# A change to a kernel

A Trainium2 kernel in raw Bass. Each change is traced through the code before it is run; then its result is given, and at the end why.

## The inputs

From the reference program:

~~~python
kernel_name = 'mk_seq_postln_d1_jaxref_r8_7f47a7'
~~~

The reference program's inputs, by name, type and shape:

~~~text
L0_attn_x_BSE: float32 [4, 1024, 128]
L0_attn_w_q: float32 [128, 16, 64]
L0_attn_w_k: float32 [128, 16, 64]
L0_attn_w_v: float32 [128, 16, 64]
L0_attn_w_o: float32 [128, 16, 64]
L0_ffn_W_exp: float32 [128, 512]
L0_ffn_b_exp: float32 [512]
L0_ffn_up_weights: float32 [9, 256, 2, 2]
L0_ffn_up_bias: float32 [512]
L0_ffn_down_weights: float32 [9, 256, 2, 2]
L0_ffn_W_con: float32 [512, 128]
L0_ffn_b_con: float32 [128]
L0_ffn_down_bias: float32 [128]
~~~

## The kernel

This version passes the check below. Parts that the changes do not touch are left out, as marked.

~~~python
from contextlib import ExitStack
import concourse.bass as bass
from concourse import mybir
from concourse.alu_op_type import AluOpType as ALU
ACT = mybir.ActivationFunctionType
F32 = mybir.dt.float32
F32R = mybir.dt.float32r
AX_X = mybir.AxisListType.X
P = 128
B, S, D = 4, 1024, 128
H, K = 16, 64
PAIRS = H // 2
UNITS = B * PAIRS
TILES = S // P
CH = 512
CHUNKS = S // CH
TPC = CH // P
HID = 512
# ... lines 19 to 25 stand in the diff
STEPS = [(qc, kt) for qc in range(CHUNKS) for kt in range(TPC * (qc + 1))]
NS = len(STEPS)
START = [max(0, kt * P - qc * CH) for qc, kt in STEPS]
DIAG = [kt >= TPC * qc for qc, kt in STEPS]
# ... lines 30 to 36 stand in the diff
    return sum(DIAG[:s])
def adds_until(s):
# ... lines 39 to 45 stand in the diff
MAXES += [("max", ((h, qt, 0),)) for qt in range(2, TPC) for h in range(2)]
CHUNK0_MAXES = len(MAXES)
MAXES += [("max", ((0, TPC, 1), (1, TPC, 1)))]
MAXES += [("max", ((h, qt, part),)) for qt in range(TPC, TILES) for part in range(2) for h in range(2)
          if (qt, part) != (TPC, 1)]
# ... lines 51 to 70 stand in the diff
STAGE_UNIT = [1 + 5 * n // 3 for n in range(2 * STAGES + 1)]
COMPOSE = {}
for n in range(2 * STAGES):
    for part in range(3):
        unit = STAGE_UNIT[n] + (part == 2 and STAGE_UNIT[n + 1] > STAGE_UNIT[n] + 1)
        COMPOSE.setdefault((unit, COMPOSE_AFTER[0 if unit > STAGE_UNIT[n] else part]), []).append(3 * n + part)
# ... lines 77 to 91 stand in the diff
            missing = u + 1 >= UNITS
        else:
# ... lines 94 to 101 stand in the diff
PREFETCH = [("proj", 0, 0), ("v", 0), ("proj", 1, 0), ("proj", 0, 1), ("v", 1), ("proj", 1, 1)] + MAXES + [("mt",), ("proj", 0, 0)]
SCHEDULE, NUMBER, n = [], {}, len(PREFETCH)
for u in range(UNITS):
    SCHEDULE.append([])
    for s, place, f in unit_fillers(u):
        SCHEDULE[u].append((s, place, f, n))
        NUMBER[u, f] = n
# ... lines 109 to 116 stand in the diff
assert 2 * NS % NSC == 0 and LAST_PROJ in PREFETCH
def butterfly_op(eng, y, sides, w, stage, rows, part):
    s, width = 2 ** stage, y.shape[-1]
    pairs = y.rearrange("p (n i s) -> p n s i", i=2, s=s)
    w = w.rearrange("p (n s o i) -> p n s o i", s=s, o=2, i=2)
    terms = [w[:, :, :, :, i] if rows else w[:, :, :, i, :] for i in range(2)]
# ... lines 123 to 130 left out
def post_norm_layer(nc, x, w_q, w_k, w_v, w_o, W_exp, b_exp, up_w, up_b, down_w, W_con, b_con, down_b, out):
    ctx = ExitStack()
    with ctx:
        def sb(name, shape, dt=F32):
            return ctx.enter_context(nc.sbuf_tensor(name, shape, dt))
        def sem(name):
            return ctx.enter_context(nc.semaphore(name))
        X = sb("X", [P, B * TILES, D])
        XTH = sb("XTH", [P, 2 * S], F32R)
# ... lines 140 to 152 stand in the diff
        WSV = sb("WSV", [P, 2, 2 * P], F32R)
        CMASK = sb("CMASK", [P, CH])
# ... lines 155 to 163 stand in the diff
        MV = sb("MV", [P, B * TILES, 2])
        BS = sb("BS", [P, TPC, 6])
        RSTD = sb("RSTD", [P, B * TILES])
        HALF = sb("HALF", [P, B * TILES])
        W1 = sb("W1", [P, HID])
        SW = sb("SW", [P, 2 * HID])
# ... lines 170 to 191 stand in the diff
        in_x, in_w = [sem("in_x0"), sem("in_x1")], sem("in_w")
        in_exp, in_wo, in_con, in_b, in_bc = sem("in_exp"), sem("in_wo"), sem("in_con"), sem("in_b"), sem("in_bc")
        in_rows, blocks_done, brow_in = sem("in_rows"), sem("blocks_done"), sem("brow_in")
        stage_in, composed = sem("stage_in"), sem("composed")
        consts_set = sem("consts_set")
        rows_set, ones_rows_set, bc_made = sem("rows_set"), sem("ones_rows_set"), sem("bc_made")
# ... lines 198 to 201 left out
        half_set, eps_added = sem("half_set"), sem("eps_added")
        brow_made, rstd_made, w2_made, w2_copied = sem("brow_made"), sem("rstd_made"), sem("w2_made"), sem("w2_copied")
        weights_hi, weights_lo = sem("weights_hi"), sem("weights_lo")
        v_weights_hi, v_weights_lo = sem("v_weights_hi"), sem("v_weights_lo")
        work_ready = sem("work_ready")
        work_free = [sem(f"work_free{i}") for i in range(NWORK)]
        qk_hi = sem("qk_hi")
        dup_landed = [sem("dup_landed0"), sem("dup_landed1")]
        sums_out, sums_landed, recip_made = sem("sums_out"), sem("sums_landed"), sem("recip_made")
        recip_landed, inverse_landed = sem("recip_landed"), sem("inverse_landed")
        negm_made, nrow_made, m_landed = sem("negm_made"), sem("nrow_made"), sem("m_landed")
        scores_ready, exp_done, mask_done = sem("scores_ready"), sem("exp_done"), sem("mask_done")
        pv_done, add_done, o_free = sem("pv_done"), sem("add_done"), sem("o_free")
        h1_added, stats_made = sem("h1_added"), sem("stats_made")
        x1_made, x1t_made, x1t_copied = sem("x1_made"), sem("x1t_made"), sem("x1t_copied")
        hid_ready, gelu_done, y_ready, h2_made = sem("hid_ready"), sem("gelu_done"), sem("y_ready"), sem("h2_made")
        out_made, out_stored = sem("out_made"), sem("out_stored")
        EXP_CREDIT, PV_CREDIT, ADD_CREDIT, O_CREDIT = NSC, PRING, PRING + 2, 2
        LAY = [("x", g) for g in range(2 * CHUNKS)] + [("wo", g) for g in range(CHUNKS)] + [("con", 0)]
        def lays_after(n):
# ... lines 222 to 228 stand in the diff
            return u // PAIRS % 2 * S
        def v_units(u):
            return (u + 1, 4, 0) if u % 2 else (u, 2, TPC)
        def values(u, kt):
            return VLO[:, u % 4, kt, :] if kt < TPC else VHI[:, u % 2, kt - TPC, :]
# ... lines 234 to 239 stand in the diff
            return PR[:, (unit * NS + s) % PRING, :, 0:n]
        block = ctx.enter_context(nc.Block())
        @block.sync
        def _(sp):
            sp.dma_start(X[:, 0:TILES, :], x_tiles[:, 0:TILES, :]).then_inc(in_x[0], 16)
            for n, w in enumerate((w_q, w_k, w_v)):
                sp.dma_start(WQKV[:, n, :], w.rearrange("e h k -> e (h k)")).then_inc(in_w, 16)
            sp.dma_start(BLOCKS, b_exp.rearrange("(a n) -> a n", a=HT)).then_inc(in_b, 16)
            sp.dma_start(up_b_row, up_b.rearrange("(a n) -> a n", a=1)).then_inc(in_b, 16)
            sp.dma_start(W1[:, :], W_exp).then_inc(in_exp, 16)
            def stage_weights(n):
                if n > 0:
                    sp.wait_ge(composed, 3 * n)
                w, st = (up_w, n) if n < STAGES else (down_w, 2 * STAGES - 1 - n)
                src = w[st:st + 1].rearrange("a k i o -> a (k i o)").broadcast_to([P, 2 * HID])
                sp.dma_start(SW[:, :], src).then_inc(stage_in, 16)
            for st in range(STAGES):
                w = up_w[st:st + 1].rearrange("s k i o -> s (k i o)")
                if st < BLOCK_STAGES:
                    sp.dma_start(inner_w[st], w.rearrange("s (a n) -> (s a) n", a=HT)).then_inc(in_rows, 16)
                else:
                    sp.dma_start(outer_w[st - BLOCK_STAGES], w).then_inc(in_rows, 16)
            sp.dma_start(X[:, TILES:, :], x_tiles[:, TILES:, :]).then_inc(in_x[1], 16)
            def copies(unit):
                par = unit % 2
                A, Bh = slice(0, K), slice(K, P)
                for c in range(CHUNKS):
                    cols = slice(c * CH, (c + 1) * CH)
                    sp.wait_ge(qk_hi, (unit * 2 * CHUNKS + (2 * c + 1)))
# ... lines 269 to 271 left out
                    sp.wait_ge(qk_hi, (unit * 2 * CHUNKS + (2 * c + 2)))
                    for h, half in ((0, A), (1, Bh)):
                        sp.dma_start(KH1[half, par, h, cols].bitcast(F32), KHL[half, par, h, cols].bitcast(F32))\
                            .then_inc(dup_landed[c], 16)
            def rows(unit):
                par = unit % 2
                sp.wait_ge(nrow_made, (unit + 1))
                for h in range(2):
# ... lines 280 to 295 stand in the diff
            sp.dma_start(BROW, BLOCKS).then_inc(brow_in, 16)
            sp.dma_start(wo_nat, w_o.rearrange("e h k -> e (h k)")).then_inc(in_wo, 16)
            sp.dma_start(wcon_nat, W_con.rearrange("(t p) d -> p t d", p=P)).then_inc(in_con, 16)
            sp.dma_start(BC[:, :], b_con.rearrange("(a n) -> a n", a=1).broadcast_to([P, D])).then_inc(in_bc, 16)
            sp.dma_start(down_row, down_b.rearrange("(a n) -> a n", a=1).broadcast_to([P, D])).then_inc(in_bc, 16)
            rows(0)
# ... lines 302 to 316 stand in the diff
            for g in range(B * CHUNKS):
                sp.wait_ge(out_made, (g + 1) * TPC)
                sp.dma_start(out_tiles[:, g * TPC:(g + 1) * TPC, :],
                             X[:, g * TPC:(g + 1) * TPC, :]).then_inc(out_stored, 16)
            sp.wait_ge(out_stored, 16 * B * CHUNKS)
        @block.gpsimd
        def _(pool):
            nc.gpsimd.memset(IDN[:], 0.0).then_inc(pool_self, 1)
            nc.gpsimd.memset(CMASK[:], 0.0).then_inc(pool_self, 1)
# ... lines 326 to 331 left out
            nc.gpsimd.memset(ONES[:], 1.0).then_inc(consts_set, 1)
            nc.gpsimd.memset(HALF[:], -0.5).then_inc(half_set, 1)
            pool.wait_ge(half_set, 1)
            nc.gpsimd.memset(KH1[K:P, :, 0, :].bitcast(F32), 1.0).then_inc(ones_rows_set, 1)
            pool.wait_ge(ones_rows_set, 1)
            nc.gpsimd.memset(KH1[0:K, :, 1, :].bitcast(F32), 1.0).then_inc(ones_rows_set, 1)
            pool.wait_ge(ones_rows_set, 2)
            pool.sem_inc(add_done, ADD_CREDIT)
            pool_n = 2
            pool.wait_ge(in_b, 32)
            pool.wait_ge(in_rows, 16 * STAGES)
            for st in range(STAGES):
                y, scratch, w = (BLOCKS, block_scratch, inner_w[st]) if st < BLOCK_STAGES else \
                    (BROW, row_scratch, outer_w[st - BLOCK_STAGES])
                if st == BLOCK_STAGES:
                    pool.sem_inc(blocks_done, 1)
                    pool.wait_ge(brow_in, 16)
                for part in range(3):
                    butterfly_op(nc.gpsimd, y, scratch, w, st, True, part).then_inc(pool_self, 1)
# ... lines 351 to 353 left out
            nc.gpsimd.tensor_tensor(BROW[:, :], BROW[:, :], up_b_row, ALU.add).then_inc(brow_made, 1)
            fill = nc.gpsimd.to_reg(0.0)
            def mask(unit, s):
                if not DIAG[s]:
                    return
                pool.wait_ge(exp_done, (unit * (2 * NS) + (2 * s + 2 + EXP_CREDIT)))
                pool.sem_inc(pool_passed, 1)
# ... lines 361 to 363 left out
            def add(unit, s):
                qc, kt = STEPS[s]
                if kt == 0:
                    return
                if DIAG[s]:
# ... lines 369 to 384 stand in the diff
                if n == 0:
                    pool.wait_ge(in_exp, 16)
                if n == 3 * STAGES:
                    pool.wait_ge(laid_copied, len(LAY))
                if part == 0:
                    pool.wait_ge(stage_in, 16 * (st + 1))
                if n > 0 and part != 1:
# ... lines 392 to 398 stand in the diff
                        add(u, s - 1)
# ... lines 400 to 417 stand in the diff
                deviation(g * TPC, (g + 1) * TPC)
        @block.tensor
        def _(pe):
# ... lines 421 to 439 left out
            def take_work(at):
                if at >= NWORK:
                    pe.wait_ge(work_free[at % NWORK], at // NWORK)
                return WORK[at % NWORK]
            def evacuated(at):
                pe.wait_ge(work_free[at % NWORK], (at // NWORK + 1))
            def filler(u, f, at):
                w = take_work(at)
                if f[0] == "proj":
                    _, n, c = f
# ... lines 450 to 456 left out
                elif f[0] == "v":
                    unit, _, tile = v_units(u)
                    if f[1] == 0:
                        pe.wait_ge(v_weights_lo, unit // 2 + 1)
                    for i in range(2):
                        lo = tokens_of(unit) + (tile + 2 * f[1] + i) * P
# ... lines 463 to 466 left out
                elif f[0] == "max":
# ... lines 468 to 475 left out
                    for h, qt, part in pieces:
                        lo, n = keys_of(part, qt)
                        t = nc.tensor.matmul(w[:, at_col:at_col + n], QH[:, nxt, h, qt * P:(qt + 1) * P],
                                             KHL[:, nxt, h, lo:lo + n], start=True, stop=True)
                        at_col += n
                elif f[0] == "mt":
                    pe.wait_ge(negm_made, u + 2)
                    t = nc.tensor.transpose(w[0:2 * TILES, 0:P], NEGM[:, :], IDN[:])
                elif f[0] == "lay":
# ... lines 485 to 506 stand in the diff
                par = unit % 2
                q0, n = qc * CH + START[s], CH - START[s]
                for h in range(2):
                    use = 2 * s + h
                    dst = SC[use % NSC][:, 0:n]
                    pe.wait_ge(exp_done, unit * 2 * NS + use + 1)
# ... lines 513 to 523 left out
            def pv(unit, s):
                qc, kt = STEPS[s]
                n = CH - START[s]
                if kt == 0:
                    pe.wait_ge(o_free, (unit * (CHUNKS) + (qc + 1)))
                if DIAG[s]:
                    pe.wait_ge(mask_done, (unit * (ND) + diags_until(s + 1)))
                else:
                    pe.wait_ge(exp_done, (unit * (2 * NS) + (2 * s + 2 + EXP_CREDIT)))
# ... lines 533 to 555 left out
            for i in range(HT):
                t = nc.tensor.matmul(lay_banks[len(LAY) % 4][:, i:i + 1], BROW[:, i * P:(i + 1) * P], ONES[0:1, 0:1],
                                     start=True, stop=True)
            t.then_inc(laid_made, 1)
            pe.wait_ge(ones_rows_set, 2)
            pe.wait_ge(laid_copied, len(LAY) + 1)
            for u in range(UNITS):
# ... lines 563 to 576 stand in the diff
                pe.wait_ge(x1t_copied, g + 1)
# ... lines 578 to 584 stand in the diff
                if g >= 2:
# ... lines 586 to 611 stand in the diff
        def _(act):
            def hi(dst, src):
                return nc.scalar.activation(dst, src, ACT.Copy)
            def stage_weights(unit):
                col = unit % PAIRS * P
                hi(WST[:, 0, :, :], WQKV[:, 0:2, col:col + P]).then_inc(weights_hi, 1)
            def stage_v_weights(unit):
                col = unit % PAIRS * P
                hi(WSV[:, 0, :], WQKV[:, 2, col:col + 2 * P]).then_inc(v_weights_hi, 1)
            nc.scalar.preload_act_table_set("natural_log_exp_and_others")
            def lay(n):
                act.wait_ge(laid_made, n + 1)
                hi(XTH[:, n * CH:(n + 1) * CH], lay_banks[n % 4]).then_inc(xt_hi, 1)
            for n in range(CHUNKS):
                lay(n)
            act.wait_ge(in_w, 48)
            stage_weights(0)
# ... lines 629 to 635 stand in the diff
                    _, n, c = f
                    nxt = (u + 1 + (f == EARLY)) % 2
                    cols = slice(c * CH, (c + 1) * CH)
                    T = QH if n == 0 else KHL
                    hi(T[0:K, nxt, 0, cols], w[0:K, :])
                    hi(T[K:P, nxt, 1, cols], w[K:P, :]).then_inc(qk_hi, 1)
                elif f[0] == "v":
                    unit, slots, tile = v_units(u)
                    if f[1] == 0 and u > 0:
                        act.wait_ge(pv_done, (u - u % 2) * NS + PV_CREDIT)
                    V = VHI if tile else VLO
                    dst = V[:, unit % slots:unit % slots + 2, 2 * f[1]:2 * f[1] + 2, :].rearrange("p u t k -> p t u k")
                    hi(dst, w[:, :].rearrange("p (t u k) -> p t u k", t=2, u=2)).then_inc(free, 1)
                elif f[0] == "lay":
# ... lines 650 to 660 stand in the diff
                n, use = CH - START[s], 2 * s + h
                act.wait_ge(scores_ready, (unit * (2 * NS) + (use + 1)))
                if h == 0:
                    before, back = (s - PRING, 0) if s >= PRING else (s - PRING + NS, -NA)
                    act.wait_ge(pv_done, (unit * (NS) + (s + 1 - PRING + PV_CREDIT)))
                    act.wait_ge(add_done, (unit * (NA) + (adds_reading(before) + back + ADD_CREDIT)))
                nc.scalar.activation(prob(unit, s)[:, h, :], SC[use % NSC][:, 0:n], ACT.Exp,
                                     scale=K ** -0.5).then_inc(exp_done, 1)
# ... lines 669 to 680 left out
            for u in range(UNITS):
                for s in range(NS):
                    exp(u, s, 0)
                    for place in range(3):
                        for f, n in fillers_at(u, s, place):
                            evacuate(u, f, n)
                            if f != LAST_PROJ or u + 2 < UNITS:
# ... lines 688 to 694 stand in the diff
                    if t_ == 0 and g > DOWN_LAG:
                        act.wait_ge(y_ready, g - DOWN_LAG)
                    nc.scalar.activation(G[g % (DOWN_LAG + 1)][:, t_, :], hid_banks[t_], ACT.Gelu,
                                         bias=BIAS1[:, t_:t_ + 1]).then_inc(gelu_done, 1)
        @block.vector
        def _(dve):
            links = [0]
            def link(op):
                links[0] += 1
                op.then_inc(dve_self, 1)
                dve.wait_ge(dve_self, links[0])
            def lo(dst, src, hi_part):
# ... lines 707 to 727 left out
            def stage_low(unit):
                col = unit % PAIRS * P
                dve.wait_ge(weights_hi, unit + 1)
                lo(WST[:, 1, :, :], WQKV[:, 0:2, col:col + P], WST[:, 0, :, :]).then_inc(weights_lo, 1)
            def stage_v_low(unit):
                col = unit % PAIRS * P
                dve.wait_ge(v_weights_hi, unit // 2 + 1)
                lo(WSV[:, 1, :], WQKV[:, 2, col:col + 2 * P], WSV[:, 0, :]).then_inc(v_weights_lo, 1)
# ... lines 736 to 739 left out
            def consume(u, f, at):
                w = WORK[at % NWORK]
                free = work_free[at % NWORK]
                if f[0] == "proj":
                    _, n, c = f
                    unit = u + 1 + (f == EARLY)
                    nxt = unit % 2
                    done = {(0, 0): 1, (1, 0): 2, (0, 1): 3, (1, 1): 4}[(n, c)]
                    dve.wait_ge(qk_hi, unit * 4 + done)
# ... lines 749 to 756 left out
                    op.then_inc(free, 1)
                elif f[0] == "max":
                    pieces = f[1]
                    dve.wait_ge(work_ready, at + 1)
                    at_col = 0
                    for h, qt, part in pieces:
                        _, n = keys_of(part, qt)
# ... lines 764 to 771 left out
                    op.then_inc(free, 1)
                    if f == MAXES[-1]:
                        dve.wait_ge(free, at // NWORK + 1)
                        nc.vector.tensor_reduce(NEGM[:, :], MP[:, :, :], AX_X, ALU.max,
                                                negate=True).then_inc(negm_made, 1)
                elif f[0] == "mt":
                    dve.wait_ge(work_ready, at + 1)
                    if u >= 0:
                        dve.wait_ge(m_landed, (u + 1) * 32)
                    nc.vector.tensor_copy(NROW[:, :], w[0:2 * TILES, 0:P]).then_inc(nrow_made, 1)
                    dve.wait_ge(nrow_made, u + 2)
                    dve.sem_inc(free, 1)
                elif f[0] == "lay":
                    dve.wait_ge(xt_hi, 2 * CHUNKS + (f[1] - 2) * LAY_UNITS + f[2] + 1)
# ... lines 786 to 811 stand in the diff
                        if at != s:
                            continue
                        if f[0] != "v" and f[0] != "norm":
                            consume(u, f, n)
                        if f == MAXES[0] and u + 2 < UNITS:
# ... lines 817 to 826 stand in the diff
                    consume(-2 if n == 0 else -1, f, n)
                for job in lays_after(n):
                    lay(job)
                if f == LAST_PROJ:
                    stage_low(1)
            dve.wait_ge(in_bc, 32)
# ... lines 833 to 862 stand in the diff
                    nc.vector.bn_stats(BS[:, i, :], X[:, g * TPC + i, :]).then_inc(h1_added, 1)
                dve.wait_ge(h1_added, (B * CHUNKS + g + 1) * TPC)
# ... lines 865 to 891 stand in the diff
        "L0_ffn_down_bias"]
_OUTS = [((B, S, D), "float32")]
def kernel(**inputs):
# ... lines 895 to 900 left out
    for name in _INS:
        a = _np.ascontiguousarray(inputs[name])
        arrays[f"in_{name}_dram"] = a
        args.append(nc.dram_tensor(f"in_{name}_dram", a.shape, _mybir.dt.from_np(a.dtype), kind="ExternalInput").ap())
    for i, (shape, dtype) in enumerate(_OUTS):
        dt = _mybir.dt.from_np(_np.dtype(dtype))
        args.append(nc.dram_tensor(f"out_{i}_dram", shape, dt, kind="ExternalOutput").ap())
# ... lines 908 to 911 left out
~~~

## The check

Each version is built for the chip and then run in the instruction-level simulator with its race detector on. The run must end, and the outputs must be finite and agree with the reference within bounds. A version can fail by a data race, a semaphore race, a deadlock, NaN or inf, wrong values, a read of memory that it has not written, or a refusal by the build. The simulator fills memory that was never written with NaN and refuses most reads of bytes that still belong to an earlier tile. The race detector takes semaphore waits and drains, with what follows from them, as order. Queue order serves between TensorE's matmuls and transposes, except in the row-tile case below; on another engine it does not order a compute instruction's write after an earlier compute instruction's read, whatever the distance. It also counts as data races, when nothing orders them, two engines on one PSUM bank and 32-partition quadrant, reads included; two matmuls from different row tiles of one tiling mode into one bank and quadrant; and two Pool instructions in which different Q7 cores both read or both write the same 16 partitions, the cores being counted from each operand's start partition. A wait on an engine's compute instruction covers its earlier compute instructions. Most reads of SBUF or PSUM bytes last written under another tensor's name are refused, padding included.

## Change 1, to the kernel above

~~~diff
--- before.py
+++ after.py
@@ -19,7 +19,6 @@
 HT = HID // P
 STAGES = 9
 BLOCK_STAGES = 7
-AHEAD = 3
 DOWN_LAG = 3
 EPS = 1e-5
 LOWEST = -3.0e38
@@ -30,7 +29,7 @@
 ND = sum(DIAG)
 SUMS = [(2 if START[s] else 1) if STEPS[s][1] == 1 else int(STEPS[s][1] > 1) for s in range(NS)]
 NA = sum(SUMS)
-PRING = 5
+PRING = 9
 LAST_OF = [max(s for s in range(NS) if STEPS[s][0] == qc) for qc in range(CHUNKS)]
 FIRST_OF = [min(s for s in range(NS) if STEPS[s][0] == qc) for qc in range(CHUNKS)]
 def diags_until(s):
@@ -39,7 +38,7 @@
     return sum(SUMS[:s]) if s >= 0 else -sum(SUMS[s:])
 def adds_reading(s):
     return adds_until(s + 2 if STEPS[s][1] == 0 else s + 1)
-PV_AFTER = {1: [-3, -2, -1], 2: [0, 1], 6: [2, 3], 9: [4, 5, 6], 11: [7, 8]}
+PV_AFTER = {1: [-4, -3, -2, -1], 6: [0, 1, 2, 3], 9: [4, 5, 6, 7]}
 PV_LEFT = [s + NS for ss in PV_AFTER.values() for s in ss if s < 0]
 assert sorted(s % NS for ss in PV_AFTER.values() for s in ss) == list(range(NS))
 MAXES = [("max", ((h, 0, 0), (h, 1, 0))) for h in range(2)]
@@ -51,20 +50,20 @@
 BETWEEN, BEHIND, LATE = range(3)
 FILL = [[[], [], []] for _ in range(NS)]
 FILL[0] = [[], [("proj", 1, 0)], [("proj", 0, 1)]]
-FILL[1] = [[("proj", 1, 1)], [("v", 0)], [("norm", 1, 1)] + MAXES[0:1]]
+FILL[1] = [[("proj", 1, 1)], [("v", 0)], [("norm", 1)] + MAXES[0:1]]
 FILL[3] = [MAXES[1:2], [], MAXES[2:5]]
 FILL[4] = [[], [], [("v", 1)] + MAXES[5:7]]
 FILL[5] = [MAXES[7:8], [], MAXES[8:9]]
-FILL[6] = [MAXES[9:10], MAXES[10:11], [("norm", 0, 0)] + MAXES[11:13]]
+FILL[6] = [MAXES[9:10], MAXES[10:11], MAXES[11:13]]
 FILL[7] = [MAXES[13:14], MAXES[14:16], MAXES[16:17]]
 FILL[8] = [[], [], MAXES[17:19]]
 FILL[9] = [MAXES[19:20], MAXES[20:21], [("mt",)]]
 FILL[10] = [[], [("proj", 0, 0)], []]
 COMPOSE_AFTER = [0, 6, 7]
-SCALE_AFTER = {5: (1, 1), 10: (0, 0)}
-RECIP_AFTER = {2: (1, 1), 7: (0, 0)}
+RECIP_AFTER = 3
+SCALE_AFTER = 5
+OUT_AT = ((7, 2), (4, 2))
 FILLERS = [(s, place, f) for s in range(NS) for place in range(3) for f in FILL[s][place]]
-NORM_BACK = {f[1]: f[2] for _, _, f in FILLERS if f[0] == "norm"}
 EARLY = ("proj", 0, 0)
 LAST_PROJ = ("proj", 1, 1)
 assert sum(f[0] == "max" for _, _, f in FILLERS) == len(MAXES)
@@ -77,15 +76,18 @@
 assert all(len(ops) == 1 for ops in COMPOSE.values()) and max(unit for unit, _ in COMPOSE) < UNITS
 NWORK = 4
 LAY_UNITS = TILES // 2
-OUT_AT = {0: (2, 2), 1: (4, 2), 2: (7, 2), 3: (9, 2)}
 LAY_AT = (8, 2)
-OUT_TILES = TILES // len(OUT_AT)
+EARLY_GROUPS = 2 * (B - 1)
+X1_AT = {("x1", g): (UNITS - 1, 2 * g, 2) for g in range(EARLY_GROUPS)} | {("w2", 0): (UNITS - 1, 11, 2)}
+NORMALISE_AT = {g: (UNITS - EARLY_GROUPS + g, 3) for g in range(EARLY_GROUPS)}
+DEVIATION_AT = {(b + 1) * PAIRS + 2: b for b in range(B - 1)}
+OUT_BACK = {0: 1, 1: 2}
 def unit_fillers(u):
     b, n = u // PAIRS, u % PAIRS
     rows = []
     for s, place, f in FILLERS:
         if f[0] == "norm":
-            missing = u - f[2] < 0
+            missing = u < 1
         elif f == EARLY:
             missing = u + 2 >= UNITS
         elif f[0] == "v":
@@ -94,8 +96,9 @@
             missing = u + 1 >= UNITS
         if not missing:
             rows.append((s, place, f))
-    if b > 0 and n == 0:
-        rows += [OUT_AT[i] + (("out", b - 1, i),) for i in OUT_AT]
+    if u >= 2:
+        rows.append(OUT_AT[u % 2] + (("out", u % 2, u - OUT_BACK[u % 2]),))
+    rows += [(s, place, f) for f, (unit, s, place) in X1_AT.items() if unit == u]
     if 0 < b < B - 1 and n < LAY_UNITS:
         rows.append(LAY_AT + (("lay", b + 1, n),))
     return sorted(rows, key=lambda row: row[:2])
@@ -109,8 +112,7 @@
         n += 1
 NUMBER |= {(-1 - (i == len(PREFETCH) - 1) * 0, f): i for i, f in enumerate(PREFETCH[:-1])}
 NUMBER |= {(-2, EARLY): 0, (-1, EARLY): len(PREFETCH) - 1}
-LAST_NORM = n
-LAST_OUT = n + 1
+LAST_NORM, LAST_UP, LAST_OUT = n, n + 1, n + 3
 def fillers_at(u, s, place):
     return [(f, n) for at, p, f, n in SCHEDULE[u] if (at, p) == (s, place)]
 NSC = 2
@@ -140,13 +142,13 @@
         XTL = sb("XTL", [P, 2 * S], F32R)
         WQKV = sb("WQKV", [P, 3, H * K])
         WOT = sb("WOT", [P, PAIRS, D])
-        OT = sb("OT", [P, PAIRS, S])
+        OT = sb("OT", [P, 3, CHUNKS, CH])
         QH = sb("QH", [P, 2, 2, S], F32R)
         QL = sb("QL", [P, 2, 2, S], F32R)
         KHL = sb("KHL", [P, 2, 2, S], F32R)
         KH1 = sb("KH1", [P, 2, 2, S], F32R)
         PR = sb("PR", [P, PRING, 2, CH])
-        SUM = sb("SUM", [P, CHUNKS, 2, CH])
+        SUM = sb("SUM", [P, 3, 2, CH])
         VLO = sb("VLO", [P, 4, TPC, 2 * K])
         VHI = sb("VHI", [P, 2, TPC, 2 * K])
         WST = sb("WST", [P, 2, 2, P], F32R)
@@ -155,9 +157,9 @@
         IDN = sb("IDN", [P, P])
         ONES = sb("ONES", [P, K])
         R0 = sb("R0", [P, CH])
-        R = sb("R", [P, CH])
-        RCOL = sb("RCOL", [P, 2, CH // K])
-        RROW = nc.dram_tensor("RROW", [2, CH], F32, kind="Internal").ap()
+        R = sb("R", [P, CHUNKS, CH])
+        RCOL = sb("RCOL", [P, 2, 4 * CH // P])
+        RROW = nc.dram_tensor("RROW", [2, CHUNKS * CH], F32, kind="Internal").ap()
         MP = sb("MP", [P, 2 * TILES, 2])
         NEGM = sb("NEGM", [P, 2 * TILES])
         NROW = sb("NROW", [2 * TILES, P], F32R)
@@ -170,22 +172,21 @@
         W2 = sb("W2", [P, HT, D])
         BC = sb("BC", [P, D])
         BIAS1 = sb("BIAS1", [P, HT])
-        inner_w = [OT[0:HT, st // 4, st % 4 * 2 * P:(st % 4 + 1) * 2 * P] for st in range(BLOCK_STAGES)]
-        outer_w = [OT[0:1, 2 + i, :] for i in range(STAGES - BLOCK_STAGES)]
-        BLOCKS = R[0:HT, 0:P]
+        ot_flat = OT[:, :, :, :].rearrange("p a q c -> p (a q c)")
+        inner_w = [ot_flat[0:HT, st * 2 * P:(st + 1) * 2 * P] for st in range(BLOCK_STAGES)]
+        BLOCKS = R[0:HT, 0, 0:P]
         w_raw = PR[:, :, :, :].rearrange("p a h c -> p (a h c)")
         wo_nat = w_raw[:, 0:1024]
         wcon_nat = w_raw[:, 1024:1536].rearrange("p (t d) -> p t d", t=HT)
         up_b_row = w_raw[0:1, 2048:2048 + HID]
+        outer_w = [w_raw[0:1, 3072 + i * S:3072 + (i + 1) * S] for i in range(STAGES - BLOCK_STAGES)]
         fly = SUM[:, :, :, :].rearrange("p a h c -> p (a h c)")
         block_scratch, row_scratch = fly[0:HT, 0:2 * P], fly[0:1, 0:2 * HID]
         down_row = w_raw[:, 2560:2560 + D]
         BROW = R0[0:1, :]
         w2t = W2[:, :, :].rearrange("p t d -> p (t d)")
-        ot_flat = OT[:, :, :].rearrange("p a s -> p (a s)")
-        x1T = [CMASK[:, :], SUM[:, 1, 0, :]]
-        G = [ot_flat[:, HT * i * CH:HT * (i + 1) * CH].rearrange("p (t c) -> p t c", t=HT)
-             for i in range(DOWN_LAG + 1)]
+        x1T = [WQKV[:, g // 2, g % 2 * CH:(g % 2 + 1) * CH] for g in range(EARLY_GROUPS)]
+        G = [w_raw[:, i * HT * CH:(i + 1) * HT * CH].rearrange("p (t c) -> p t c", t=HT) for i in range(DOWN_LAG + 1)]
         SC = [ctx.enter_context(nc.psum_tensor(f"SC{i}", [P, CH], F32)) for i in range(NSC)]
         O = [ctx.enter_context(nc.psum_tensor(f"O{i}", [P, CH], F32)) for i in range(2)]
         WORK = [ctx.enter_context(nc.psum_tensor(f"WORK{i}", [P, CH], F32)) for i in range(NWORK)]
@@ -222,7 +223,8 @@
             return [CHUNKS + (n - 8) // 2] if n >= 8 and n % 2 == 0 and CHUNKS + (n - 8) // 2 < len(LAY) else []
         assert CHUNKS + (len(PREFETCH) - 9) // 2 >= len(LAY)
         lay_banks = [SC[0][:, :], SC[1][:, :], O[0][:, :], O[1][:, :]]
-        hid_banks = [SC[0][:, :], SC[1][:, :], WORK[2][:, :], WORK[3][:, :]]
+        hid_banks = [SC[0][:, :], SC[1][:, :], WORK[LAST_UP % NWORK][:, :], WORK[(LAST_UP + 1) % NWORK][:, :]]
+        y_banks = [WORK[LAST_OUT % NWORK], WORK[(LAST_OUT + 1) % NWORK]]
         x_tiles = x.rearrange("b (t p) d -> p (b t) d", p=P)
         out_tiles = out.rearrange("b (t p) d -> p (b t) d", p=P)
         def tokens_of(u):
@@ -234,6 +236,10 @@
         def keys_of(part, qt):
             lo = part * CH
             return lo, min(CH, (qt + 1) * P - lo)
+        def ones_sums(unit, qc):
+            return SUM[:, (unit * CHUNKS + qc) % 3, :, :]
+        def attended(pair, qc):
+            return OT[:, pair % 3, qc, :]
         def prob(unit, s, n=None):
             qc, kt = STEPS[s]
             n = CH - START[s] if n is None else n
@@ -280,16 +286,16 @@
                     row = K if h == 0 else 0
                     dst = QL[row:row + 1, par, h, :].rearrange("a (t c) -> a t c", t=TILES)
                     sp.dma_start(dst.bitcast(F32), NROW[h * TILES:(h + 1) * TILES, :].bitcast(F32)).then_inc(m_landed, 16)
-            def inverses(unit, qc):
-                norms = unit * (CHUNKS) + qc
-                sp.wait_ge(sums_out, (norms + 1))
-                sp.dma_start(RCOL[:, 0, :], R0[0:P:K, :].rearrange("a (p e) -> a p e", p=K)).then_inc(sums_landed, 16)
-                sp.wait_ge(recip_made, (norms + 1))
-                sp.wait_ge(o_free, (norms + O_CREDIT))
+            def inverses(unit):
+                sp.wait_ge(sums_out, unit + 1)
+                sp.dma_start(RCOL[:, 0, :], R0[0:P:P // 4, :].rearrange("a (p e) -> a p e", p=P // 4)).then_inc(sums_landed, 16)
+                sp.wait_ge(recip_made, unit + 1)
+                sp.wait_ge(o_free, unit * CHUNKS + O_CREDIT)
                 sp.dma_start(RROW.rearrange("h (p e) -> (h p) e", p=K), RCOL[:, 1, :]).then_inc(recip_landed, 16)
-                sp.wait_ge(recip_landed, (norms * (16) + 16))
+                sp.wait_ge(recip_landed, unit * 16 + 16)
                 for h in range(2):
-                    sp.dma_start(R[h * K:(h + 1) * K, :], RROW[h:h + 1, :].broadcast_to([K, CH])).then_inc(inverse_landed, 16)
+                    sp.dma_start(R[h * K:(h + 1) * K, :, :].rearrange("p q c -> p (q c)"),
+                                 RROW[h:h + 1, :].broadcast_to([K, CHUNKS * CH])).then_inc(inverse_landed, 16)
             copies(0)
             sp.sem_inc(sums_landed, 16)
             sp.wait_ge(blocks_done, 1)
@@ -302,15 +308,14 @@
             for u in range(UNITS):
                 if u + 1 < UNITS:
                     copies(u + 1)
-                if u >= NORM_BACK[1]:
-                    inverses(u - NORM_BACK[1], 1)
-                inverses(u, 0)
+                if u > 0:
+                    inverses(u - 1)
                 if u + 1 < UNITS:
                     rows(u + 1)
                 for n in range(2 * STAGES):
                     if STAGE_UNIT[n] - 1 == u:
                         stage_weights(n)
-            inverses(UNITS - 1, 1)
+            inverses(UNITS - 1)
             sp.wait_ge(m_landed, 32 * UNITS)
             for c in range(CHUNKS):
                 sp.wait_ge(dup_landed[c], 64 * UNITS)
@@ -369,16 +374,17 @@
                     pool.wait_ge(mask_done, (unit * (ND) + diags_until(s + 1)))
                 else:
                     pool.wait_ge(exp_done, (unit * (2 * NS) + (2 * s + 2 + EXP_CREDIT)))
-                total = SUM[:, qc, :, START[s]:]
+                total = ones_sums(unit, qc)[:, :, START[s]:]
                 if kt > 1:
                     pool.wait_ge(add_done, (unit * (NA) + (adds_until(s) + ADD_CREDIT)))
                     nc.gpsimd.tensor_tensor(total, total, prob(unit, s), ALU.add).then_inc(add_done, 1)
                     return
-                pool.wait_ge(o_free, (unit * (CHUNKS) + (qc + 1)))
+                if unit + qc > 1:
+                    pool.wait_ge(sums_out, unit - 1 + qc)
                 first = prob(unit, FIRST_OF[qc])
                 if START[s]:
                     pool.sem_inc(pool_passed, 1)
-                    nc.gpsimd.tensor_copy(SUM[:, qc, :, 0:START[s]], first[:, :, 0:START[s]]).then_inc(add_done, 1)
+                    nc.gpsimd.tensor_copy(ones_sums(unit, qc)[:, :, 0:START[s]], first[:, :, 0:START[s]]).then_inc(add_done, 1)
                 nc.gpsimd.tensor_tensor(total, first[:, :, START[s]:], prob(unit, s), ALU.add).then_inc(add_done, 1)
             def compose(n):
                 st, part = n // 3, n % 3
@@ -392,7 +398,18 @@
                     pool.wait_ge(composed, n)
                 y, stage = (W1[:, :], st) if st < STAGES else (w2t, 2 * STAGES - 1 - st)
                 butterfly_op(nc.gpsimd, y, None, SW[:, :], stage, st < STAGES, part).then_inc(composed, 1)
+            deviations = [0]
+            def deviation(lo, hi):
+                rs = RSTD[:, lo:hi]
+                nc.gpsimd.tensor_scalar(rs, MV[:, lo:hi, 1], EPS, None, ALU.add).then_inc(eps_added, 1)
+                deviations[0] += 1
+                pool.wait_ge(eps_added, deviations[0])
+                nc.gpsimd.tensor_tensor(rs, rs, HALF[:, 0:hi - lo], ALU.pow).then_inc(rstd_made, 1)
             for u in range(UNITS):
+                if u in DEVIATION_AT:
+                    b = DEVIATION_AT[u]
+                    pool.wait_ge(stats_made, (b + 1) * TILES)
+                    deviation(b * TILES, (b + 1) * TILES)
                 for s in range(NS):
                     mask(u, s)
                     if s > 0:
@@ -400,18 +417,8 @@
                     for n in COMPOSE.get((u, s), []):
                         compose(n)
                 add(u, NS - 1)
-            deviations = [0]
-            def deviation(lo, hi):
-                rs = RSTD[:, lo:hi]
-                nc.gpsimd.tensor_scalar(rs, MV[:, lo:hi, 1], EPS, None, ALU.add).then_inc(eps_added, 1)
-                deviations[0] += 1
-                pool.wait_ge(eps_added, deviations[0])
-                nc.gpsimd.tensor_tensor(rs, rs, HALF[:, 0:hi - lo], ALU.pow).then_inc(rstd_made, 1)
-            pool.wait_ge(half_set, 1)
-            pool.wait_ge(stats_made, (B - 1) * TILES)
-            deviation(0, AHEAD * TPC)
             pool.wait_ge(stats_made, B * TILES)
-            deviation(AHEAD * TPC, B * TILES)
+            deviation((B - 1) * TILES, B * TILES)
             for g in range(B * CHUNKS):
                 pool.wait_ge(x1_made, (g + 1) * TPC)
                 pool.wait_ge(stats_made, (B * CHUNKS + g + 1) * TPC)
@@ -485,22 +492,32 @@
                     for i in range(2):
                         t = nc.tensor.transpose(w[:, i * P:(i + 1) * P], X[:, f[1] * TILES + 2 * f[2] + i, :], IDN[:])
                 elif f[0] == "out":
-                    _, b, i = f
-                    pe.wait_ge(o_free, ((b + 1) * PAIRS - 1) * CHUNKS + i * OUT_TILES // TPC + 1 + O_CREDIT)
-                    for k in range(OUT_TILES):
-                        tok = (i * OUT_TILES + k) * P
-                        for pr in range(PAIRS):
-                            t = nc.tensor.matmul(w[:, k * P:(k + 1) * P], OT[:, pr, tok:tok + P], WOT[:, pr, :],
-                                                 start=pr == 0, stop=pr == PAIRS - 1)
+                    _, qc, last = f
+                    pe.wait_ge(o_free, last * CHUNKS + qc + 1 + O_CREDIT)
+                    for k in range(TPC):
+                        for pair in (last - 1, last):
+                            t = nc.tensor.matmul(w[:, k * P:(k + 1) * P], attended(pair, qc)[:, k * P:(k + 1) * P],
+                                                 WOT[:, pair % PAIRS, :], start=pair < last, stop=pair == last)
+                elif f[0] == "x1":
+                    pe.wait_ge(x1_made, (f[1] + 1) * TPC)
+                    for i in range(TPC):
+                        t = nc.tensor.transpose(w[:, i * P:(i + 1) * P], X[:, f[1] * TPC + i, :], IDN[:])
+                elif f[0] == "w2":
+                    pe.wait_ge(composed, 6 * STAGES)
+                    for i in range(HT):
+                        t = nc.tensor.transpose(w[:, i * P:(i + 1) * P], w2t[:, i * P:(i + 1) * P], IDN[:])
                 else:
-                    norm(f, w, u)
+                    norm(w, u - 1)
                     return
                 t.then_inc(work_ready, 1)
-            def norm(f, w, unit):
-                _, qc, before = f
-                pe.wait_ge(add_done, ((unit - before) * NA + (adds_until(LAST_OF[qc] + 1) + ADD_CREDIT)))
+            def norm(w, unit):
+                pe.wait_ge(add_done, (unit + 1) * NA + ADD_CREDIT)
+                M = P // 4
                 for h in range(2):
-                    t = nc.tensor.matmul(w[h * K:(h + 1) * K, :], ONES[:, :], SUM[:, qc, h, :], start=True, stop=True)
+                    for qc in range(CHUNKS):
+                        at_row = (h * CHUNKS + qc) * M
+                        t = nc.tensor.matmul(w[at_row:at_row + M, :], ONES[:, 0:M], ones_sums(unit, qc)[:, h, :],
+                                             start=True, stop=True)
                 t.then_inc(work_ready, 1)
             def scores(unit, s):
                 qc, kt = STEPS[s]
@@ -563,14 +580,13 @@
                 window(u)
             for s in PV_LEFT:
                 pv(UNITS - 1, s)
-            norm(("norm", 1, 0), take_work(LAST_NORM), UNITS - 1)
-            for i in OUT_AT:
-                filler(UNITS, ("out", B - 1, i), LAST_OUT + i)
+            norm(take_work(LAST_NORM), UNITS - 1)
+            pe.wait_ge(exp_done, UNITS * 2 * NS + EXP_CREDIT)
+            for i in range(2):
+                take_work(LAST_UP + i)
             def transpose_x1(g):
                 for i in range(TPC):
                     pe.wait_ge(x1_made, g * TPC + i + 1)
-                    if i == 0 and g >= 2:
-                        pe.wait_ge(x1t_copied, g - 1)
                     t = nc.tensor.transpose(O[g % 2][:, i * P:(i + 1) * P], X[:, g * TPC + i, :], IDN[:])
                 t.then_inc(x1t_made, 1)
             def up(g):
@@ -578,7 +594,7 @@
                 for t_ in range(HT):
                     if g > 0:
                         pe.wait_ge(gelu_done, (g - 1) * HT + t_ + 1)
-                    nc.tensor.matmul(hid_banks[t_], W1[:, t_ * P:(t_ + 1) * P], x1T[g % 2], start=True,
+                    nc.tensor.matmul(hid_banks[t_], W1[:, t_ * P:(t_ + 1) * P], x1T[g % EARLY_GROUPS], start=True,
                                      stop=True).then_inc(hid_ready, 1)
             def down(g):
                 pe.wait_ge(gelu_done, (g + 1) * HT)
@@ -586,26 +602,21 @@
                     pe.wait_ge(h2_made, g - 1)
                 for i in range(TPC):
                     for t_ in range(HT):
-                        t = nc.tensor.matmul(WORK[g % 2][:, i * P:(i + 1) * P], G[g % (DOWN_LAG + 1)][:, t_, i * P:(i + 1) * P],
+                        t = nc.tensor.matmul(y_banks[g % 2][:, i * P:(i + 1) * P], G[g % (DOWN_LAG + 1)][:, t_, i * P:(i + 1) * P],
                                              W2[:, t_, :], start=t_ == 0, stop=t_ == HT - 1)
                 t.then_inc(y_ready, 1)
-            pe.wait_ge(o_free, CHUNKS * UNITS + O_CREDIT)
-            pe.wait_ge(composed, 6 * STAGES)
-            transpose_x1(0)
-            transpose_x1(1)
-            for i in OUT_AT:
-                evacuated(LAST_OUT + i)
-            for g in range(B * CHUNKS):
+            for g in range(DOWN_LAG):
                 up(g)
-                if g + 2 < B * CHUNKS:
+            for qc in range(CHUNKS):
+                filler(UNITS + qc, ("out", qc, UNITS - 1), LAST_OUT + qc)
+            for qc in range(CHUNKS):
+                evacuated(LAST_OUT + qc)
+            evacuated(NUMBER[UNITS - 1, ("w2", 0)])
+            for g in range(DOWN_LAG, B * CHUNKS):
+                up(g)
+                down(g - DOWN_LAG)
+                if EARLY_GROUPS <= g + 2 < B * CHUNKS:
                     transpose_x1(g + 2)
-                if g == DOWN_LAG:
-                    for i in range(HT):
-                        t = nc.tensor.transpose(WORK[1][:, i * P:(i + 1) * P], w2t[:, i * P:(i + 1) * P], IDN[:])
-                    t.then_inc(w2_made, 1)
-                    pe.wait_ge(w2_copied, 1)
-                if g >= DOWN_LAG:
-                    down(g - DOWN_LAG)
             for g in range(B * CHUNKS - DOWN_LAG, B * CHUNKS):
                 down(g)
         @block.scalar
@@ -629,7 +640,7 @@
             stage_v_weights(0)
             def evacuate(u, f, at):
                 w, free = WORK[at % NWORK], work_free[at % NWORK]
-                if f[0] in ("max", "mt", "out"):
+                if f[0] in ("max", "mt", "out", "x1", "w2"):
                     return
                 act.wait_ge(work_ready, at + 1)
                 if f[0] == "proj":
@@ -650,11 +661,9 @@
                     lo = f[1] % 2 * S + f[2] * 2 * P
                     hi(XTH[:, lo:lo + 2 * P], w[:, 0:2 * P]).then_inc(xt_hi, 1)
                 else:
-                    _, qc, back = f
-                    norms = (u - back) * CHUNKS + qc
-                    act.wait_ge(sums_landed, norms * 16 + 16)
+                    act.wait_ge(sums_landed, (u - 1) * 16 + 16)
                     nc.scalar.activation(R0[:, :], w[:, :], ACT.Copy).then_inc(sums_out, 1)
-                    act.wait_ge(sums_out, norms + 1)
+                    act.wait_ge(sums_out, u)
                     act.sem_inc(free, 1)
             def exp(unit, s, h):
                 qc, kt = STEPS[s]
@@ -688,7 +697,7 @@
                                 staged(u, f)
                         if place == BETWEEN:
                             exp(u, s, 1)
-            evacuate(UNITS - 1, ("norm", 1, 0), LAST_NORM)
+            evacuate(UNITS, ("norm", 1), LAST_NORM)
             for g in range(B * CHUNKS):
                 for t_ in range(HT):
                     act.wait_ge(hid_ready, g * HT + t_ + 1)
@@ -786,26 +795,44 @@
                     at_tok = f[1] % 2 * S + f[2] * 2 * P
                     lo(XTL[:, at_tok:at_tok + 2 * P], w[:, 0:2 * P], XTH[:, at_tok:at_tok + 2 * P]).then_inc(free, 1)
                 elif f[0] == "out":
-                    _, b, i = f
-                    first, done = b * TILES + i * OUT_TILES, b * TILES + (i + 1) * OUT_TILES
+                    _, qc, last = f
+                    first = last // PAIRS * TILES + qc * TPC
                     dve.wait_ge(work_ready, at + 1)
-                    xs = X[:, first:done, :]
-                    nc.vector.tensor_tensor(xs, w[:, 0:OUT_TILES * P].rearrange("p (t d) -> p t d", t=OUT_TILES), xs,
-                                            ALU.add).then_inc(free, 1)
+                    xs = X[:, first:first + TPC, :]
+                    nc.vector.tensor_tensor(xs, w[:, :].rearrange("p (t d) -> p t d", t=TPC), xs, ALU.add).then_inc(free, 1)
+                    if last % PAIRS < PAIRS - 1:
+                        return
                     dve.wait_ge(free, at // NWORK + 1)
-                    for t in range(first, done):
+                    for t in range(first, first + TPC):
                         nc.vector.bn_stats(BS[:, t - first, :], X[:, t, :]).then_inc(h1_added, 1)
-                    dve.wait_ge(h1_added, done)
-                    for t in range(first, done):
+                    dve.wait_ge(h1_added, first + TPC)
+                    for t in range(first, first + TPC):
                         nc.vector.bn_aggr(MV[:, t, :], BS[:, t - first, :]).then_inc(stats_made, 1)
-            def recip(unit, qc):
-                norms = unit * (CHUNKS) + qc
-                dve.wait_ge(sums_landed, (norms * 16 + 32))
+                elif f[0] == "x1":
+                    g = f[1]
+                    dve.wait_ge(work_ready, at + 1)
+                    nc.vector.tensor_copy(x1T[g], w[:, :]).then_inc(x1t_copied, 1)
+                    dve.wait_ge(x1t_copied, g + 1)
+                    dve.sem_inc(free, 1)
+                    add_bc(g)
+                elif f[0] == "w2":
+                    dve.wait_ge(work_ready, at + 1)
+                    nc.vector.tensor_copy(w2t, w[:, :]).then_inc(free, 1)
+            def add_bc(g):
+                xs = X[:, g * TPC:(g + 1) * TPC, :]
+                bc = BC[:, :].rearrange("p (a d) -> p a d", a=1).broadcast_to([P, TPC, D])
+                link(nc.vector.tensor_tensor(xs, xs, bc, ALU.add))
+            def normalise(g, done):
+                for t in range(g * TPC, (g + 1) * TPC):
+                    nc.vector.tensor_scalar(X[:, t, :], X[:, t, :], MV[:, t, 0:1], RSTD[:, t:t + 1],
+                                            ALU.subtract, ALU.mult).then_inc(done, 1)
+            def recip(unit):
+                dve.wait_ge(sums_landed, unit * 16 + 32)
                 nc.vector.reciprocal(RCOL[:, 1, :], RCOL[:, 0, :]).then_inc(recip_made, 1)
-            def scale(unit, qc):
-                norms = unit * (CHUNKS) + qc
-                dve.wait_ge(inverse_landed, norms * 32 + 32)
-                nc.vector.tensor_tensor(OT[:, unit % PAIRS, qc * CH:(qc + 1) * CH], O[qc][:, :], R[:, :], ALU.mult).then_inc(o_free, 1)
+            def scale(unit):
+                dve.wait_ge(inverse_landed, unit * 32 + 32)
+                for qc in range(CHUNKS):
+                    nc.vector.tensor_tensor(attended(unit, qc), O[qc][:, :], R[:, qc, :], ALU.mult).then_inc(o_free, 1)
             def window(u):
                 for s in range(NS):
                     for at, _, f, n in SCHEDULE[u]:
@@ -817,10 +844,14 @@
                             stage_low(u + 2)
                         if f == MAXES[6] and u % 2 == 0 and u + 2 < UNITS:
                             stage_v_low(u + 2)
-                    if s in RECIP_AFTER and u >= RECIP_AFTER[s][1]:
-                        recip(u - RECIP_AFTER[s][1], RECIP_AFTER[s][0])
-                    if s in SCALE_AFTER and u >= SCALE_AFTER[s][1]:
-                        scale(u - SCALE_AFTER[s][1], SCALE_AFTER[s][0])
+                    if s == RECIP_AFTER and u > 0:
+                        recip(u - 1)
+                    if s == SCALE_AFTER and u > 0:
+                        scale(u - 1)
+                    for g, (unit, step) in NORMALISE_AT.items():
+                        if (unit, step) == (u, s):
+                            dve.wait_ge(rstd_made, g // CHUNKS + 1)
+                            normalise(g, x1_made)
             dve.wait_ge(consts_set, 1)
             for n, f in enumerate(PREFETCH):
                 if f[0] != "v":
@@ -833,30 +864,22 @@
             nc.vector.tensor_tensor(BC[:, :], BC[:, :], down_row, ALU.add).then_inc(bc_made, 1)
             dve.wait_ge(laid_made, len(LAY) + 1)
             nc.vector.tensor_copy(BIAS1[:, :], lay_banks[len(LAY) % 4][:, 0:HT]).then_inc(laid_copied, 1)
-            def normalise(g, done):
-                for t in range(g * TPC, (g + 1) * TPC):
-                    nc.vector.tensor_scalar(X[:, t, :], X[:, t, :], MV[:, t, 0:1], RSTD[:, t:t + 1],
-                                            ALU.subtract, ALU.mult).then_inc(done, 1)
             def copy_x1t(g):
-                dve.wait_ge(x1t_made, g + 1)
-                nc.vector.tensor_copy(x1T[g % 2], O[g % 2][:, :]).then_inc(x1t_copied, 1)
-                xs = X[:, g * TPC:(g + 1) * TPC, :]
-                bc = BC[:, :].rearrange("p (a d) -> p a d", a=1).broadcast_to([P, TPC, D])
-                link(nc.vector.tensor_tensor(xs, xs, bc, ALU.add))
+                dve.wait_ge(x1t_made, g - EARLY_GROUPS + 1)
+                dve.wait_ge(hid_ready, (g - EARLY_GROUPS + 1) * HT)
+                nc.vector.tensor_copy(x1T[g % EARLY_GROUPS], O[g % 2][:, :]).then_inc(x1t_copied, 1)
+                add_bc(g)
+            dve.wait_ge(bc_made, 1)
             for u in range(UNITS):
                 window(u)
-            recip(UNITS - 1, 1)
-            for i in OUT_AT:
-                if i == 2:
-                    scale(UNITS - 1, 1)
-                    dve.wait_ge(rstd_made, 1)
-                    for g in range(AHEAD):
-                        normalise(g, x1_made)
-                consume(UNITS, ("out", B - 1, i), LAST_OUT + i)
+            recip(UNITS - 1)
+            scale(UNITS - 1)
+            for qc in range(CHUNKS):
+                consume(UNITS + qc, ("out", qc, UNITS - 1), LAST_OUT + qc)
             def residual(g):
                 dve.wait_ge(y_ready, g + 1)
                 xs = X[:, g * TPC:(g + 1) * TPC, :]
-                nc.vector.tensor_tensor(xs, WORK[g % 2][:, :].rearrange("p (t d) -> p t d", t=TPC), xs,
+                nc.vector.tensor_tensor(xs, y_banks[g % 2][:, :].rearrange("p (t d) -> p t d", t=TPC), xs,
                                         ALU.add).then_inc(h2_made, 1)
                 dve.wait_ge(h2_made, g + 1)
                 for i in range(TPC):
@@ -865,27 +888,17 @@
                 for i in range(TPC):
                     nc.vector.bn_aggr(MV[:, g * TPC + i, :], BS[:, i, :]).then_inc(stats_made, 1)
             def result(g):
-                dve.wait_ge(rstd_made, 2 + g + 1)
+                dve.wait_ge(rstd_made, B + g + 1)
                 normalise(g, out_made)
-            dve.wait_ge(bc_made, 1)
-            for g in range(2):
-                copy_x1t(g)
+            dve.wait_ge(rstd_made, B)
+            for g in range(EARLY_GROUPS, B * CHUNKS):
+                normalise(g, x1_made)
             for g in range(B * CHUNKS):
-                if g + 2 < B * CHUNKS:
-                    copy_x1t(g + 2)
-                if g + AHEAD < B * CHUNKS:
-                    dve.wait_ge(rstd_made, 2)
-                    normalise(g + AHEAD, x1_made)
-                if g == DOWN_LAG:
-                    dve.wait_ge(w2_made, 1)
-                    nc.vector.tensor_copy(w2t, WORK[1][:, :]).then_inc(w2_copied, 1)
-                if g >= DOWN_LAG:
-                    residual(g - DOWN_LAG)
-                if g > DOWN_LAG:
-                    result(g - DOWN_LAG - 1)
-            for g in range(B * CHUNKS - DOWN_LAG, B * CHUNKS):
                 residual(g)
-                result(g - 1)
+                if g > 0:
+                    result(g - 1)
+                if g + EARLY_GROUPS < B * CHUNKS:
+                    copy_x1t(g + EARLY_GROUPS)
             result(B * CHUNKS - 1)
 _INS = ["L0_attn_x_BSE", "L0_attn_w_q", "L0_attn_w_k", "L0_attn_w_v", "L0_attn_w_o", "L0_ffn_W_exp", "L0_ffn_b_exp",
         "L0_ffn_up_weights", "L0_ffn_up_bias", "L0_ffn_down_weights", "L0_ffn_W_con", "L0_ffn_b_con",
~~~

### Trace

1. Hunks, in the diff's order.
- Constants: AHEAD removed, PRING 5 to 9, new PV_AFTER. RECIP_AFTER, SCALE_AFTER and OUT_AT become scalars or pairs, and there is one norm filler per unit.
- Schedule: OUT_BACK, X1_AT, NORMALISE_AT, DEVIATION_AT; "out" now runs per pair of units. `LAST_NORM, LAST_UP, LAST_OUT = n, n + 1, n + 3`.
- SBUF: OT, SUM, R, RCOL and PR resized, and RROW in DRAM with them; inner_w rewritten on the new OT; outer_w, x1T and G moved.
- PSUM: hid_banks and y_banks derived from LAST_UP and LAST_OUT.
- SP: `inverses(unit)` covers both chunks.
- Pool: SUM slots guarded by `sums_out`; deviations run inside the unit loop.
- PE: new out, x1, w2 and norm fillers; new tail.
- ACT: evacuate skips x1 and w2; norm counts are per unit.
- DVE: accumulating out, x1, w2, normalise in windows, new tail.

2. Space. Bytes per partition: X 16384, XTH+XTL 16384, WQKV 12288, WOT 4096, OT 12288, the four Q/K tensors 65536, PR 36864, SUM 12288, VLO+VHI 12288, WST+WSV 4096. That is 192512. CMASK, IDN, ONES, R0, R, RCOL add 2048+512+256+2048+4096+128, giving 201600. MP 128, NEGM 64, NROW 512, MV 256, BS 96, RSTD 128, HALF 128, W1 2048, SW 4096, W2 2048, BC 512, BIAS1 16 bring it to 211632. The Trainium skill (SBUF) leaves about 208 KiB, so it fits with about 1,200 to spare.

3. Ring counts. NS=12, SUMS total NA=11, ADD_CREDIT=11. Does `exp` start? At unit 0, s=8, before=11 and the wait is 11-11+11=11, which the credit meets. At s=9 it waits for one pv, and pv(0) stands after step 6. At s=5 of the next unit it needs pv(8), which stands after step 1. `scores(9)` needs only exp of step 8. No cycle.

4. SUM slots. Slot (2u+qc)%3 was last used by index 2u+qc-3. For qc=0 that is unit u-2, needing sums_out u-1; for qc=1 it is unit u-1, needing sums_out u. `pool.wait_ge(sums_out, unit - 1 + qc)` gives exactly these. The norm sits at step 1 of unit u and the first qc=1 add at step 5, so the wait can be met.

5. Norm and inverses. Row groups are (h*2+qc)*32: column tiles 0, 32, 64, 96, each its own quadrant. RCOL partition is h*64+qc*32+p with 16 elements; RROW splits each h into 64 pieces of 16, the first 32 being qc 0. The layouts agree. R is rewritten after `wait_ge(o_free, unit * CHUNKS + O_CREDIT)`, when both scales of unit-1 are done.

6. OT slots. In window u, step 5, `scale(u-1)` overwrites the slot of pair u-4. If u is odd, u-4 was finished by outs in u-3 and u-2; if even, by u-2 and u-1 (step 4). DVE consumed those outs through `work_ready` first. Out at u=2 uses pairs 0 and 1; u=31 handles qc 1 of pairs 28, 29; the tail handles 30, 31. Every pair is covered.

7. X and statistics. Batch 0 and 1 transposes precede the windows; batch 2 is laid in units 8 to 11 and first altered in unit 18. Stats for batch 0 finish in u=9, and the deviation runs at u=10; batch 2 finishes in 25, deviation at 26. `normalise(5)` is at unit 31 step 3 and PE asks for it at step 10. That order closes.

8. x1T on WQKV. Weights for unit 31 are staged in window 29, and DVE waits `weights_hi` and `v_weights_hi` before the copies in window 31. No open reader remains. outer_w lies in PR slots 3 and 4; Pool reads it before `brow_made`. Whether ACT's first exp follows that is carried through PE's later scores only if the wait on `brow_made` is in the left-out lines (533 to 555), which are not printed.

9. The last fillers. In unit 31 the final numbers are x1 group 4 = n-3, x1 group 5 = n-2, w2 = n-1. The tail takes `LAST_NORM` = n, then `take_work(LAST_UP + i)` for n+1 and n+2, then outs at n+3 and n+4. The bank choice is sound: hid_banks use (n+1)%4 and (n+2)%4, y_banks (n+3)%4 and n%4. `work_free` is per bank and no later take_work touches the two skipped banks, so those waits can be met.

10. Does `work_ready` survive the two skipped numbers? It is one semaphore, raised once by each filler (`t.then_inc(work_ready, 1)`, in `filler` or `norm`), and readers wait for `at + 1`. After numbers 0 to n-1 it is n; after the tail norm it is n+1. ACT's `evacuate(UNITS, ("norm", 1), LAST_NORM)` waits n+1: met. `take_work` holds only a wait and a return, with no increment. `up(g)` raises only `hid_ready`. So the first tail out brings `work_ready` to n+2 and the second to n+3.

11. The reader: `consume(UNITS + qc, ("out", qc, UNITS - 1), LAST_OUT + qc)` runs `dve.wait_ge(work_ready, at + 1)`, with at = n+3, so it wants n+4. The maximum ever reached is n+3. Could another increment fill the gap? The removed tail had LAST_OUT = n+1 directly after the norm, wanting n+2, which matches one increment per number. A hidden surplus of two would have let the earlier `at + 1` waits pass before their producers. No new line raises the semaphore.

12. What follows. DVE stops there before adding the first tail out. PE issues up(0..2), which can proceed with ACT's GELUs, then both outs: `scale(UNITS - 1)` precedes DVE's stop, so their o_free waits of 66 and 67 are met... the final count is 2+64=66, so the second needs checking.

13. Correction of step 12: for qc=0 the wait is 31*2+0+1+2=65 and for qc=1 it is 66; both are met. PE then reaches `evacuated(LAST_OUT + qc)`, whose increment only DVE's stuck consume gives. PE waits on DVE and DVE on an increment PE never makes. Pool waits `stats_made` for batch 3, SP waits `out_made`, and ACT waits for a later `hid_ready`.

14. Weighing. The two unsignalled numbers LAST_UP and LAST_UP+1 leave `work_ready` one short of the first tail out's wait, on every schedule. No data race or value fault was established before it; the unseen `brow_made` wait is the only loose place. The forecast is a hang in the tail, after the last unit.

Verdict before the run: it deadlocks (chance of passing: 4 in 100).

### Result

The version deadlocked.

~~~text
DeadlockException: Deadlock detected!
simulate(): machine quiescent with 23 timeline(s) still parked — deadlock:
  core 0 I-13160: parked on SemWait { wait: SyncWait { sync_type: semaphore, id: 162, ant_name: Some("hid_ready"), wait_mode: sem_ge_imm, wait_value: Some(13), wait_reg: None }, receive_overhead_ns: 8 }
  core 0 I-15740: parked on SemWait { wait: SyncWait { sync_type: semaphore, id: 135, ant_name: Some("work_ready"), wait_mode: sem_ge_imm, wait_value: Some(976), wait_reg: None }, receive_overhead_ns: 7 }
[cut]
~~~

## Trying a fix

Step 11 found this fault. The `work_ready` wait for 976 is DVE's first tail out, `at` = `LAST_OUT` = 975; LAST_UP's two silent numbers stop the count at 975. `hid_ready` 13 is ACT waiting for up(3), behind PE's `evacuated`. The tail waits need the count less two.

~~~diff
--- before.py
+++ after.py
@@ -798,5 +798,5 @@
                     _, qc, last = f
                     first = last // PAIRS * TILES + qc * TPC
-                    dve.wait_ge(work_ready, at + 1)
+                    dve.wait_ge(work_ready, at + 1 - (at >= LAST_OUT) * (LAST_OUT - LAST_UP))
                     xs = X[:, first:first + TPC, :]
                     nc.vector.tensor_tensor(xs, w[:, :].rearrange("p (t d) -> p t d", t=TPC), xs, ALU.add).then_inc(free, 1)
~~~

The tail outs now wait for 974 and 975, exactly what their own last matmuls bring, so neither read can start early. Bank numbers and `work_free` counts stay as they were, and no sequencer increment is added that could overtake the tail norm. The remaining risk is a fault in the tail: G over PR, the reused x1T slots, or the loop of residuals and transposes. Their counts close on recounting. Chance of passing: 84 in 100.

The patched version passed the check.

The run confirms that a target two lower, 974 and 975, lets the tail outs through and that the rest of the tail then ends cleanly; the patched version was not run on a chip. The patch cures the fault: each out still waits for its own last matmul's increment. It gives up no overlap and no part of the change, only the plain `at + 1` rule.

## Why change 1 failed

The deciding rule comes from the code: a wait can pass only if the increments that do not themselves depend on it can reach its value, and `work_ready` counts fillers, not reserved numbers. Before the change `LAST_OUT = n + 1` followed `LAST_NORM = n` directly, so `at + 1` and the count agreed in the tail as in the windows. The printed schedule gives n = 972: 29 prefetch numbers plus 943 in the windows. A chip would hang too; the Trainium skill's page on debugging hangs names unsatisfiable semaphore waits as a cause of hangs.

The trace in hindsight. The forecast was right. Steps 10 and 11 decided it. One figure is false: step 12 gives the `o_free` waits of the tail outs as 66 and 67. They are 65 and 66, as step 13 corrects, and the count of 66 meets both. Step 13's picture of the parked engines fits the message. Step 11 ruled out hidden extra increments by argument, since the proj, v and max lines are partly left out; the passing run agrees with that. Step 8 left the order between Pool's reads of `outer_w` and ACT's first exp to unprinted lines. The patched version does not touch that code, and its run raised no race there.

To carry over. When tile numbers double as semaphore targets (`at + 1`), check that every number reserved in a changed tail also issues one increment, or that the later targets are lowered by the silent numbers, as the patch does. Taking a number only to wait for its bank otherwise leaves every later `at + 1` wait on that semaphore too high.
